# A change to a kernel

A Trainium2 kernel in raw Bass. Each change is traced through the code before it is run; then its result is given, and at the end why.

## The inputs

From the reference program:

~~~python
kernel_name = 'mk_vit_tower_postln_d1_tok_img1024_r4_8a078d'
~~~

The reference program's inputs, by name, type and shape:

~~~text
x: float32 [16, 3, 96, 96]
L0_tok_W: float32 [768, 256]
L0_attn_ln1_g: float32 [256]
L0_attn_ln1_b: float32 [256]
L0_attn_Wqkv: float32 [256, 768]
L0_attn_bqkv: float32 [768]
L0_attn_Wo: float32 [256, 256]
L0_attn_bo: float32 [256]
L0_attn_ln2_g: float32 [256]
L0_attn_ln2_b: float32 [256]
L0_attn_W1: float32 [256, 1024]
L0_attn_b1: float32 [1024]
L0_attn_W2: float32 [1024, 256]
L0_attn_b2: float32 [256]
L0_ffn_W1: float32 [8, 256, 1024]
L0_ffn_b1: float32 [8, 1024]
L0_ffn_W2: float32 [8, 1024, 256]
L0_ffn_b2: float32 [8, 256]
L0_ffn_Wr: float32 [256, 8]
L0_ffn_br: float32 [8]
~~~

## The kernel

This version passes the check below. Parts that the changes do not touch are left out, as marked.

~~~python
from contextlib import ExitStack
import numpy as np
import concourse.bass as bass
from concourse.bass import ds
from concourse import mybir
ALU = mybir.AluOpType
ACT = mybir.ActivationFunctionType
F32 = mybir.dt.float32
BF16 = mybir.dt.bfloat16
I32 = mybir.dt.int32
AX = mybir.AxisListType.X
P = 128
IMGS, SEQ, D, H, HD = 16, 36, 256, 16, 16
TOK = IMGS * SEQ
KT = D // P
TILES = [(t, min(P, TOK - t)) for t in range(0, TOK, P)]
NT = len(TILES)
PATCH_K = 3 * 16 * 16 // P
F = 1024
FT = F // P
E = 8
PAIRS = IMGS // 2
HG = 3
GROUPS = [(o, min(HG, H - o)) for o in range(0, H, HG)]
VW = HD + 1
HB = 3 * HG
OT_AT = 2 * HB * VW
HO = 2 * HB
CH = P
NCH = (TOK - E) // CH + E
EXP_W = KT * F + FT * D
EB_W = F + D
ROW_W = D + 2
EPS = 1e-5
NEG = -1e30
def const_layout():
    at, out = 0, {}
    for name, w in (("ident", P), ("headmask", 4), ("cos", NT * HD), ("sin", NT * HD), ("before", P), ("ones", P),
                    ("vmask", H * VW), ("causal", 8 * SEQ), ("id64", 64), ("valid", NT), ("tokno", NT), ("thr", E * NT),
                    ("upto", E * E), ("chunkno", NCH * E), ("eidx", E)):
        out[name] = (at, at + w)
        at += w
    return out, at
def shape_constants():
    lay, width = const_layout()
    c = np.zeros((P, width), np.float32)
    p = np.arange(P)
    def put(name, a):
        lo, hi = lay[name]
        c[:, lo:hi] = np.broadcast_to(a, (P,) + a.shape[1:]).reshape(P, hi - lo)
    put("ident", np.eye(P))
    put("headmask", ((p[:, None] % 64) // HD == np.arange(4)[None, :]).astype(np.float32))
    inv = 1.0 / 10000.0 ** (np.arange(0, HD, 2, dtype=np.float32) / np.float32(HD))
    pos = ((p[:, None] + P * np.arange(NT)[None, :]) % SEQ).astype(np.float32)
    ang = pos[:, :, None] * np.concatenate([inv, inv]).astype(np.float32)[None, None, :]
    sign = np.where(np.arange(HD) < HD // 2, -1.0, 1.0)
    put("cos", np.cos(ang))
    put("sin", np.sin(ang) * sign)
    put("before", (p[:, None] < p[None, :]).astype(np.float32))
    put("ones", np.ones((P, P)))
    vm = (p[:, None] // SEQ == np.arange(H)[None, :] % HG).astype(np.float32)
    put("vmask", np.repeat(vm, VW, axis=1))
    q = p % 64
    ca = np.where((q[:, None] < SEQ) & (np.arange(SEQ)[None, :] > q[:, None]), NEG, 0.0)
    put("causal", np.tile(ca, (1, 8)))
    put("id64", (q[:, None] == np.arange(64)[None, :]).astype(np.float32))
    put("valid", (p[:, None] + P * np.arange(NT)[None, :] < TOK).astype(np.float32))
    put("tokno", p[:, None] + P * np.arange(NT)[None, :] + 1.0)
    put("thr", np.tile(CH * np.arange(NT), E)[None, :])
# ... lines 70 to 73 left out
def tower(nc, xT_d, tokw_d, wqkv_d, wo_d, w1_d, w2_d, we_d, wr_d, rows_d, cols_d, eb_d, const_d, out_d):
    ctx = ExitStack()
    with ctx:
        def sb(name, shape, dt=F32):
            return ctx.enter_context(nc.sbuf_tensor(name, shape, dt))
        def sem(name):
            return ctx.enter_context(nc.semaphore(name))
        lay, cw = const_layout()
        const = sb("const", [P, cw])
        def cst(name):
            return const[:, lay[name][0]:lay[name][1]]
        ident = cst("ident")
        xs_dram = nc.dram_tensor("chunk_rows", [NCH * CH, ROW_W], F32, kind="Internal").ap()
        eb_dram = nc.dram_tensor("expert_bias_parts", [3, E * EB_W], BF16, kind="Internal").ap()
        v_dram = nc.dram_tensor("v_scratch", [TOK, D], F32, kind="Internal").ap()
        RES = 3
# ... lines 90 to 92 left out
        def carve(n):
            at[0] += n
            assert at[0] <= (E - RES) * EXP_W
            return early[:, at[0] - n:at[0]]
        vb = carve(IMGS * HO * VW).rearrange("p (i o c) -> p i o c", i=IMGS, o=HO)
        vrep = carve(IMGS * D).rearrange("p (i c) -> p i c", i=IMGS)
        tokw = carve(PATCH_K * D).rearrange("p (k n) -> p k n", k=PATCH_K)
        wqkv = carve(KT * 3 * D).rearrange("p (k n) -> p k n", k=KT)
# ... lines 101 to 120 left out
        XE_END = ROW_W + D + 2 * F
# ... lines 122 to 127 left out
        QTW = TOK + 32
# ... lines 129 to 131 left out
        pT = scr[:, 4800:4800 + 1536].rearrange("p (b g n) -> p b g n", b=2, g=len(GROUPS))
        on = scr[:, 6336:6336 + 2 * HO * HD].rearrange("p (b n) -> p b n", b=2)
        xe = scr[:, 0:ROW_W]
        xeT = scr[:, ROW_W:ROW_W + D].rearrange("p (k n) -> p k n", k=KT)
# ... lines 136 to 141 left out
        zero = pay[:, 0, :]
        est = sb("est", [P, 16])
        eti = sb("eti", [P, 1], I32)
        EBP = E * EB_W // P
        ebf = sb("ebf", [P, 3, EBP])
        ebp = sb("ebp", [P, 3, EBP], BF16)
        lg = sb("lg", [P, NT, E])
        lmax = sb("lmax", [P, NT])
        first = sb("first", [P, NT, E])
        gate = sb("gate", [P, NT])
        onehot = sb("onehot", [P, NT, E])
        onehotb = sb("onehotb", [P, NT, E], BF16)
        beforeb = sb("beforeb", [P, P], BF16)
        onesb = sb("onesb", [P, P], BF16)
        cnt = sb("cnt", [P, 4, E])
        tmp = sb("tmp", [P, NCH * E])
        meta = sb("meta", [P, NCH + 1])
        metai = sb("metai", [P, NCH + 1], I32)
        row = sb("row", [P, NT])
        rowi = sb("rowi", [P, NT], I32)
        mx = sb("mx", [P, 2, H])
        rinv = sb("rinv", [P, 2, HO])
        caus = sb("caus", [P, 8 * SEQ], BF16)
        id64 = sb("id64b", [P, 64], BF16)
        bank = [ctx.enter_context(nc.psum_tensor(f"bank{b}", [P, 512], F32)) for b in range(4)]
        bank45 = ctx.enter_context(nc.psum_tensor("bank45", [P, 1024], F32))
        bank += [bank45[:, 0:512], bank45[:, 512:1024]]
        bank67 = ctx.enter_context(nc.psum_tensor("bank67", [P, 1024], F32))
        bank += [bank67[:, 0:512], bank67[:, 512:1024]]
        xt_in = [sem(f"xt_in{k}") for k in range(PATCH_K)]
        const_in = sem("const_in")
        rows_in = sem("rows_in")
        wqkv_in = sem("wqkv_in")
        mlp_in = sem("mlp_in")
        vt_out = [sem(f"vt_out{i}") for i in range(NT)]
        vrep_in = sem("vrep_in")
        out_st = sem("out_st")
        tok_mm = sem("tok_mm")
        res_ready = sem("res_ready")
        dve = sem("dve")
        pl = sem("pl")
        nrm_ready = [sem(f"nrm_ready{l}") for l in range(3)]
        nT_mm = [sem(f"nT_mm{l}") for l in range(3)]
        nT_ready = [sem(f"nT_ready{l}") for l in range(3)]
        qk_mm = sem("qk_mm")
        v_mm = sem("v_mm")
        qk_ready = sem("qk_ready")
        ropec_ready = sem("ropec_ready")
        ropes_ready = sem("ropes_ready")
        rope_ready = sem("rope_ready")
        vt_ready = sem("vt_ready")
        qkT_mm = sem("qkT_mm")
        qT_ready = sem("qT_ready")
        km_ready = sem("km_ready")
        qpad_ready = sem("qpad_ready")
        mask_ready = sem("mask_ready")
        vb_ready = sem("vb_ready")
        score_mm = sem("score_mm")
        dif_ready = sem("dif_ready")
        prob_ready = sem("prob_ready")
        pT_mm = sem("pT_mm")
        pT_ready = sem("pT_ready")
        av_mm = sem("av_mm")
        on_ready = sem("on_ready")
        oT_mm = sem("oT_mm")
        oT_ready = sem("oT_ready")
        mid_ready = sem("mid_ready")
        wo_mm = sem("wo_mm")
        x2_ready = sem("x2_ready")
        hx_ready = sem("hx_ready")
        up_mm = sem("up_mm")
        hid_ready = sem("hid_ready")
        down_mm = sem("down_mm")
        x3_ready = sem("x3_ready")
        we_in = [sem(f"we_in{e}") for e in range(E)]
        eb_in = sem("eb_in")
        eb_split = sem("eb_split")
        ebp_out = sem("ebp_out")
        ebr_in = sem("ebr_in")
        zero_ready = sem("zero_ready")
        rows_cleared = sem("rows_cleared")
        bf_ready = sem("bf_ready")
        logit_mm = sem("logit_mm")
        shift_ready = sem("shift_ready")
        expl_ready = sem("expl_ready")
        onehot_ready = sem("onehot_ready")
        rank_mm = sem("rank_mm")
        stat_ready = sem("stat_ready")
        row_ready = sem("row_ready")
        pay_ready = sem("pay_ready")
        meta_ready = sem("meta_ready")
        xs_out = sem("xs_out")
        xe_in = sem("xe_in")
        xeT_mm = sem("xeT_mm")
        xeT_ready = sem("xeT_ready")
        eup_mm, eg_ready, egT_mm, egT_ready = ([sem(f"{name}{s}") for s in range(2)] for name in
                                               ("eup_mm", "eg_ready", "egT_mm", "egT_ready"))
        ey_mm = sem("ey_mm")
        xk_ready = sem("xk_ready")
        y_room = sem("y_room")
        eout_ready = sem("eout_ready")
        store_begun = sem("store_begun")
        eout_room = sem("eout_room")
        estep = [sem(f"estep{j}") for j in range(14)]
        block = ctx.enter_context(nc.Block())
        def inverse_root(eng, link, vh, y, a, b, var):
            link(eng.tensor_scalar(vh, var, EPS, -0.5, ALU.add, ALU.mult))
            link(eng.tensor_scalar(y.bitcast(I32), vh.bitcast(I32), -0.5, float(0x5F3759DF - 0x40400000),
                                   ALU.mult, ALU.add))
            for _ in range(3):
                if y.shape[1] == 1:
                    link(eng.scalar_tensor_tensor(out=b, in0=y, scalar=y, in1=vh, op0=ALU.mult, op1=ALU.mult))
                else:
                    link(eng.tensor_tensor(a, y, y, ALU.mult))
                    link(eng.tensor_tensor(b, a, vh, ALU.mult))
                link(eng.scalar_tensor_tensor(out=y, in0=b, scalar=1.5, in1=y, op0=ALU.add, op1=ALU.mult))
        def chunks_in_use(eng):
            eng.wait_ge(meta_ready, 2)
            return eng.value_load(metai[0:1, NCH:NCH + 1], min_val=1, max_val=NCH)
        @block.sync
        def _(sp):
            for k in range(PATCH_K):
                sp.dma_start(xT[:, k, :], xT_d[:, k, :]).then_inc(xt_in[k], 16)
                sp.dma_start(tokw[:, k, :], tokw_d[:, k, :]).then_inc(xt_in[k], 16)
            sp.dma_start(const[:, :], const_d).then_inc(const_in, 16)
            sp.dma_start(cols[:, :], cols_d).then_inc(const_in, 16)
            sp.dma_start(rows[:, :], rows_d.broadcast_to((P, 5 * D + E))).then_inc(rows_in, 16)
            sp.dma_start(wqkv[:, :, :], wqkv_d).then_inc(wqkv_in, 16)
            sp.dma_start(wo[:, :, :], wo_d).then_inc(mlp_in, 16)
            sp.dma_start(w1[:, :, :], w1_d).then_inc(mlp_in, 16)
            sp.dma_start(w2[:, :, :], w2_d).then_inc(mlp_in, 16)
            sp.dma_start(wr[:, :, :], wr_d).then_inc(mlp_in, 16)
            sp.dma_start(ebf[:, 0, :], eb_d).then_inc(eb_in, 16)
            sp.wait_ge(zero_ready, 1)
            sp.dma_start(xs_dram.rearrange("(c p) d -> p c d", p=CH),
                         zero.rearrange("p (o d) -> p o d", o=1).broadcast_to((P, NCH, ROW_W)))\
                .then_inc(rows_cleared, 16)
            for i, (t0, n) in enumerate(TILES):
                sp.wait_ge(vt_ready, i + 1)
                sp.dma_start(v_dram[t0:t0 + n, :], vt[0:n, i, :]).then_inc(vt_out[i], 16)
            for i in range(NT):
                sp.wait_ge(vt_out[i], 16)
            for j in range(HG):
                sp.dma_start(vrep[SEQ * j:SEQ * (j + 1), :, :],
                             v_dram.rearrange("(i k) c -> k i c", k=SEQ)).then_inc(vrep_in, 16)
            for e in range(RES):
                sp.dma_start(we[:, e * EXP_W:(e + 1) * EXP_W], we_d[e]).then_inc(we_in[e], 16)
            sp.wait_ge(eb_split, 3)
            sp.dma_start(eb_dram.rearrange("s (p c) -> p s c", p=P), ebp[:, :, :]).then_inc(ebp_out, 16)
            sp.wait_ge(av_mm, PAIRS)
            sp.wait_ge(ebp_out, 16)
            for e in range(RES, 6):
                sp.dma_start(we[:, e * EXP_W:(e + 1) * EXP_W], we_d[e]).then_inc(we_in[e], 16)
            sp.wait_ge(oT_ready, PAIRS)
            sp.dma_start(ebr, eb_dram).then_inc(ebr_in, 16)
            sp.wait_ge(down_mm, NT)
            sp.wait_ge(hx_ready, NT)
            for e in range(6, E):
                sp.dma_start(we[:, e * EXP_W:(e + 1) * EXP_W], we_d[e]).then_inc(we_in[e], 16)
            n_chunks = chunks_in_use(sp)
            sp.wait_ge(xs_out, 16 * NT)
            sp.dma_start(xe, xs_dram[0:CH, :]).then_inc(xe_in, 16)
            with sp.Fori(1, NCH) as c:
                with sp.If(c < n_chunks):
                    sp.wait_ge(xeT_mm, c)
                    sp.wait_ge(xk_ready, c)
                    sp.dma_start(xe, xs_dram[ds(c * CH, CH), :]).then_inc(xe_in, 16)
        @block.tensor
        def _(pe):
            def transpose_tile(l, i):
                t0, n = TILES[i]
                b = bank[(1 if l == 2 else 5) + i % 2]
                pe.wait_ge(nrm_ready[l], i + 1)
                if i >= 2:
                    pe.wait_ge(nT_ready[l], i - 1)
                for k in range(KT):
                    last = pe.transpose(b[:, k * P:k * P + n], nrm[l][0:n, i, k * P:(k + 1) * P], ident[0:n, 0:n])
                last.then_inc(nT_mm[l], 1)
            for k in range(PATCH_K):
                pe.wait_ge(xt_in[k], 32)
# ... lines 322 to 345 left out
            def turn_qk(i):
                t0, n = TILES[i]
                pe.wait_ge(rope_ready, i + 1)
                if i == 0:
                    pe.wait_ge(res_ready, NT)
                else:
                    pe.wait_ge(qT_ready, i)
                    pe.wait_ge(km_ready, i)
                for j in range(4):
                    last = pe.transpose(bank[4 + 3 * (j // 2)][:, (j % 2) * P:(j % 2) * P + n], ropec[0:n, i % 2, j * P:(j + 1) * P],
                                        ident[0:n, 0:n])
                last.then_inc(qkT_mm, 1)
# ... lines 358 to 366 left out
            def scores(p):
# ... lines 368 to 375 left out
                for half in range(2):
                    s = [bank[2 * (p % 2) + half][64 * im:64 * im + 64, :] for im in range(2)]
                    r = slice(64 * half, 64 * half + 64)
                    for im in range(2):
                        pe.matmul(s[im][:, 0:8 * SEQ], id64[r, :], caus[r, :], start=True, stop=False,
                                  skip_group_check=True)
                    for t in range(KT):
                        for im in range(2):
                            q0 = (2 * p + im) * SEQ
                            last = pe.matmul(s[im][:, t * 4 * SEQ:(t + 1) * 4 * SEQ], qT[r, t, q0:q0 + 64],
                                             km[r, t, :, q0:q0 + SEQ], start=False, stop=True, skip_group_check=True)
                last.then_inc(score_mm, 1)
            def turn_probs(p):
                pe.wait_ge(prob_ready, p + 1)
                if p >= 1:
                    pe.wait_ge(pT_ready, p)
                else:
                    pe.wait_ge(nT_ready[0], NT)
                for g, (o, nh) in enumerate(GROUPS):
                    last = pe.transpose(bank45[0:nh * SEQ, g * P:(g + 1) * P],
                                        prob[:, p % 2, o * SEQ:(o + nh) * SEQ], ident)
                last.then_inc(pT_mm, 1)
            def values(p):
                pe.wait_ge(pT_ready, p + 1)
                pe.wait_ge(vb_ready, p + 2)
                if p >= 1:
                    pe.wait_ge(on_ready, p)
                    pe.wait_ge(oT_ready, p)
                for g, (o, nh) in enumerate(GROUPS):
                    dst = bank[6 + g // 3][:, 0:2 * HB * VW].rearrange("p (i n) -> p i n", i=2)
                    last = pe.matmul(dst[:, :, (g % 3) * HG * VW:(g % 3 + 1) * HG * VW], pT[0:nh * SEQ, p % 2, g, :],
                                     vb[0:nh * SEQ, 2 * p:2 * p + 2, o:o + HG, :].rearrange("p i o c -> p i (o c)"),
                                     start=True, stop=True)
                last.then_inc(av_mm, 1)
            def turn_out(p):
                pe.wait_ge(on_ready, p + 1)
                for k in range(KT):
                    last = pe.transpose(bank[6 + k][:, OT_AT:OT_AT + P], on[:, p % 2, k * P:(k + 1) * P], ident)
                last.then_inc(oT_mm, 1)
            def out_proj(i):
                t0, n = TILES[i]
                if i == 0:
                    pe.wait_ge(mlp_in, 64)
                    pe.wait_ge(dif_ready, PAIRS)
                if i == 4:
                    pe.wait_ge(pT_ready, PAIRS)
                pe.wait_ge(oT_ready, -(-(t0 + n) // (2 * SEQ)))
                for k in range(KT):
                    last = pe.matmul(bank[i][0:n, 0:D], oT[:, k, t0:t0 + n], wo[:, k, :],
                                     start=(k == 0), stop=(k == KT - 1))
                last.then_inc(wo_mm, 1)
            for p in range(PAIRS + 3):
                if p < PAIRS:
                    scores(p)
                if 3 <= p:
                    turn_out(p - 3)
                if 1 <= p <= PAIRS:
                    turn_probs(p - 1)
                if 2 <= p <= PAIRS + 1:
                    values(p - 2)
                if p >= PAIRS:
                    out_proj(p - PAIRS)
            for i in range(3, NT):
                out_proj(i)
            HT = TOK // 2
            half_tiles = [-(-HT * (s + 1) // P) for s in range(2)]
            for s in range(2):
                for i in range(half_tiles[s - 1] if s else 0, half_tiles[s]):
                    transpose_tile(1, i)
                pe.wait_ge(nT_ready[1], half_tiles[s])
# ... lines 446 to 455 left out
            for i, (t0, n) in enumerate(TILES):
                pe.wait_ge(hid_ready, FT if t0 + n <= HT else 2 * FT)
                if i == 1:
                    pe.wait_ge(nT_ready[1], NT)
# ... lines 460 to 463 left out
            def logits(i):
                t0, n = TILES[i]
                pe.wait_ge(nT_ready[2], i + 1)
                for k in range(KT):
                    last = pe.matmul(bank[3][0:n, i * E:(i + 1) * E], nT[:, k, t0:t0 + n], wr[:, k, :],
                                     start=(k == 0), stop=(k == KT - 1))
                return last
# ... lines 471 to 478 left out
            for i in range(NT + 1):
                for j in range(min(i + 1, NT)):
                    last = pe.matmul(bank[4][:, i * E:(i + 1) * E], beforeb[:, :] if j == i else onesb[:, :],
                                     onehotb[:, j, :], start=(j == 0), stop=(j == min(i, NT - 1)))
            last.then_inc(rank_mm, 1)
            def turn_rows(c):
                pe.wait_ge(xe_in, 16 * (c + 1))
                for k in range(KT):
                    last = pe.transpose(bank[5][:, k * P:(k + 1) * P], xe[:, k * P:(k + 1) * P], ident)
                last.then_inc(xeT_mm, 1)
            def expert_up(c, e):
                pe.wait_ge(xeT_ready, c + 1)
                for s in range(2):
                    pe.matmul(bank[s][:, :], onesb[0:3, :], ebr[:, ds(e * EB_W + s * 512, 512)],
                              start=True, stop=False)
                    for k in range(KT):
                        last = pe.matmul(bank[s][:, :], xeT[:, k, :], we[:, ds(e * EXP_W + k * F + s * 512, 512)],
                                         start=False, stop=(k == KT - 1))
                    last.then_inc(eup_mm[s], 1)
            def turn_hidden(done):
                for s in range(2):
                    pe.wait_ge(eg_ready[s], done)
                    for j in range(4 * s, 4 * s + 4):
                        last = pe.transpose(bank[2 + s][:, (j % 4) * P:(j % 4 + 1) * P], eg[:, j * P:(j + 1) * P],
                                            ident)
                    last.then_inc(egT_mm[s], 1)
            def expert_down(done, e):
                pe.wait_ge(egT_ready[0], done)
                pe.wait_ge(y_room, done)
                pe.matmul(bank[6][:, 0:D], onesb[0:3, :], ebr[:, ds(e * EB_W + F, D)], start=True, stop=False)
                for j in range(FT):
                    if j == 4:
                        pe.wait_ge(egT_ready[1], done)
                    last = pe.matmul(bank[6][:, 0:D], egT[:, j, :], we[:, ds(e * EXP_W + KT * F + j * D, D)],
                                     start=False, stop=(j == FT - 1))
                last.then_inc(ey_mm, 1)
            n_chunks = chunks_in_use(pe)
            def expert_of(c):
                return pe.value_load(metai[0:1, ds(c, 1)], min_val=0, max_val=E - 1)
# ... lines 518 to 535 left out
        def _(v):
            count = [0]
            def link(ins):
                count[0] += 1
                ins.then_inc(dve, 1)
                v.wait_ge(dve, count[0])
            def stats(src, i):
                n = TILES[i][1]
                link(v.bn_stats(bst[0:n, i, :], src[0:n, i, :]))
                v.bn_aggr(mv[0:n, i, :], bst[0:n, i, :]).then_inc(stat_ready, 1)
            seen = [0]
            def normalise(l, src, lo, hi):
                seen[0] += hi - lo
                v.wait_ge(stat_ready, seen[0])
                vh, y, a, b = (nw[:, j, lo:hi] for j in range(4))
                inverse_root(v, link, vh, y, a, b, mv[:, lo:hi, 1])
                for i in range(lo, hi):
                    n = TILES[i][1]
                    v.tensor_scalar(nrm[l][0:n, i, 0:D], src[0:n, i, :], mv[0:n, i, 0:1], nw[0:n, 1, i:i + 1],
                                    ALU.subtract, ALU.mult).then_inc(nrm_ready[l], 1)
            def empty_qkv(i):
                t0, n = TILES[i]
# ... lines 558 to 568 left out
                if i >= 2:
                    v.wait_ge(rope_ready, i - 1)
                q4 = qk[0:n, i % 2, :].rearrange("p (h a c) -> p h a c", a=2, c=HD // 2)
                s4 = ropes[0:n, i % 2, :].rearrange("p (h a c) -> p h a c", a=2, c=HD // 2)
                sn = cst("sin")[0:n, i * HD:(i + 1) * HD].rearrange("p (o a c) -> p o a c", o=1, a=2)
                for a in range(2):
                    last = v.tensor_tensor(s4[:, :, a, :], q4[:, :, 1 - a, :],
                                           sn[:, :, a, :].broadcast_to((n, 2 * H, HD // 2)), ALU.mult)
                last.then_inc(ropes_ready, 1)
            def mask_keys(i):
                t0, n = TILES[i]
                v.wait_ge(qkT_mm, i + 1)
                for t in range(KT):
                    src = bank[7][:, t * P:t * P + n].rearrange("p (o n) -> p o n", o=1).broadcast_to((P, 4, n))
                    hm = cst("headmask").rearrange("p (h o) -> p h o", o=1).broadcast_to((P, 4, n))
                    last = v.tensor_tensor(km[:, t, :, t0:t0 + n], src, hm, ALU.mult)
                last.then_inc(km_ready, 1)
            link(v.memset(mv[:, :, :], 1.0))
# ... lines 587 to 597 left out
            def soft_in(p):
# ... lines 599 to 604 left out
                for half in range(2):
                    s = bank[2 * (p % 2) + half][:, 0:8 * SEQ].rearrange("p (h k) -> p h k", k=SEQ)
                    link(v.tensor_reduce(mx[:, p % 2, 8 * half:8 * half + 8], s, AX, ALU.max))
                for half in range(2):
                    s = bank[2 * (p % 2) + half][:, 0:8 * SEQ].rearrange("p (h k) -> p h k", k=SEQ)
                    m = mx[:, p % 2, 8 * half:8 * half + 8].rearrange("p (h o) -> p h o", o=1).broadcast_to((P, 8, SEQ))
                    d = dif[:, p % 2, half * 8 * SEQ:(half + 1) * 8 * SEQ].rearrange("p (h k) -> p h k", k=SEQ)
                    last = v.tensor_tensor(d, s, m, ALU.subtract)
                last.then_inc(dif_ready, 1)
            def soft_out(p):
                v.wait_ge(av_mm, p + 1)
                if p >= 2:
                    v.wait_ge(oT_mm, p - 1)
                o4 = bank67[:, :].rearrange("p (b n) -> p b n", b=2)[:, :, 0:2 * HB * VW]\
                    .rearrange("p b (i o c) -> p b i o c", i=2, c=VW)
                for im in range(2):
                    r = slice(64 * im, 64 * im + 64)
                    last = v.reciprocal(rinv[r, p % 2, :].rearrange("p (b h) -> p b h", b=2), o4[r, :, im, :, HD])
                link(last)
                for im in range(2):
                    r = slice(64 * im, 64 * im + 64)
                    for b in range(2):
                        last = v.tensor_tensor(
                            on[r, p % 2, b * HB * HD:(b + 1) * HB * HD].rearrange("p (o c) -> p o c", c=HD),
                            o4[r, b, im, :, 0:HD],
                            rinv[r, p % 2, b * HB:(b + 1) * HB].rearrange("p (h o) -> p h o", o=1)
                            .broadcast_to((64, HB, HD)), ALU.mult)
                last.then_inc(on_ready, 1)
            for p in range(PAIRS + 2):
                if p < PAIRS:
                    soft_in(p)
                if p >= 2:
                    soft_out(p - 2)
            for lo, hi in ((0, 3), (3, NT)):
                for i in range(lo, hi):
                    n = TILES[i][1]
                    v.wait_ge(wo_mm, i + 1)
# ... lines 642 to 644 left out
                    stats(x2, i)
                normalise(1, x2, lo, hi)
            v.wait_ge(rows_cleared, 16)
            for lo, hi in ((0, NT - 1), (NT - 1, NT)):
                for i in range(lo, hi):
                    n = TILES[i][1]
                    v.wait_ge(down_mm, i + 1)
                    v.wait_ge(hx_ready, i + 1)
                    link(v.tensor_tensor(mid[0:n, i, :], bank[(4 + i) % 8][0:n, 0:D], res[0:n, i, :], ALU.add))
                    stats(mid, i)
                normalise(2, mid, lo, hi)
            lgb = [P, NT, E]
            v.tensor_copy(pay[:, :, D + 1], cst("tokno")).then_inc(pay_ready, 1)
            v.wait_ge(logit_mm, 1)
            full = NT - 1
            last_n = TILES[full][1]
            br = rows[:, 5 * D:5 * D + E].rearrange("p (o e) -> p o e", o=1)
            link(v.tensor_tensor(lg[:, 0:full, :], bank[3][:, 0:full * E].rearrange("p (i e) -> p i e", e=E),
                                 br.broadcast_to((P, full, E)), ALU.add))
            link(v.tensor_tensor(lg[0:last_n, full, :], bank[3][0:last_n, full * E:NT * E], rows[0:last_n, 5 * D:],
                                 ALU.add))
            link(v.tensor_reduce(lmax[:, :], lg[:, :, :], AX, ALU.max))
            top = lmax[:, :].rearrange("p (i o) -> p i o", o=1).broadcast_to(lgb)
            link(v.tensor_tensor(first[:, :, :], lg[:, :, :], top, ALU.is_equal))
            v.tensor_tensor(lg[:, :, :], lg[:, :, :], top, ALU.subtract).then_inc(shift_ready, 1)
            eidx = cst("eidx").rearrange("p (o e) -> p o e", o=1).broadcast_to(lgb)
            link(v.scalar_tensor_tensor(out=first[:, :, :], in0=first[:, :, :], scalar=-float(E), in1=eidx,
                                        op0=ALU.mult, op1=ALU.add))
            link(v.tensor_reduce(row[:, :], first[:, :, :], AX, ALU.min))
            link(v.tensor_tensor(onehot[:, :, :], first[:, :, :],
                                 row[:, :].rearrange("p (i o) -> p i o", o=1).broadcast_to(lgb), ALU.is_equal))
            valid = cst("valid").rearrange("p (i o) -> p i o", o=1).broadcast_to(lgb)
            v.tensor_tensor(onehotb[:, :, :], onehot[:, :, :], valid, ALU.mult).then_inc(onehot_ready, 1)
            v.wait_ge(expl_ready, 1)
            link(v.tensor_reduce(gate[:, :], lg[:, :, :], AX, ALU.add))
# ... lines 680 to 684 left out
            t5 = tmp[:, 0:E * NT].rearrange("p (e j) -> p e j", e=E)
            link(v.tensor_tensor(t5, cnt[:, 0, :].rearrange("p (e o) -> p e o", o=1).broadcast_to((P, E, NT)),
                                 cst("thr").rearrange("p (e j) -> p e j", e=E), ALU.is_gt))
            link(v.tensor_reduce(cnt[:, 1, :], t5, AX, ALU.add))
            t8 = tmp[:, 0:E * E].rearrange("p (a b) -> p a b", a=E)
            link(v.tensor_tensor(t8, cnt[:, 1, :].rearrange("p (o e) -> p o e", o=1).broadcast_to((P, E, E)),
                                 cst("upto").rearrange("p (a b) -> p a b", a=E), ALU.mult))
            link(v.tensor_reduce(cnt[:, 2, :], t8, AX, ALU.add))
            link(v.tensor_tensor(cnt[:, 3, :], cnt[:, 2, :], cnt[:, 1, :], ALU.subtract))
            link(v.scalar_tensor_tensor(out=first[:, :, :],
                                        in0=cnt[:, 3, :].rearrange("p (o e) -> p o e", o=1).broadcast_to(lgb),
                                        scalar=float(CH), in1=ranks, op0=ALU.mult, op1=ALU.add))
            link(v.tensor_tensor(first[:, :, :], first[:, :, :], onehot[:, :, :], ALU.mult))
            link(v.tensor_reduce(row[:, :], first[:, :, :], AX, ALU.add))
            v.tensor_copy(rowi[:, :], row[:, :]).then_inc(row_ready, 1)
            tc = tmp[:, :].rearrange("p (c e) -> p c e", e=E)
            link(v.tensor_tensor(tc, cnt[:, 2, :].rearrange("p (o e) -> p o e", o=1).broadcast_to((P, NCH, E)),
                                 cst("chunkno").rearrange("p (c e) -> p c e", e=E), ALU.is_le))
            link(v.tensor_reduce(meta[:, 0:NCH], tc, AX, ALU.add))
            v.tensor_copy(metai[:, 0:NCH], meta[:, 0:NCH]).then_inc(meta_ready, 1)
            v.tensor_copy(metai[:, NCH:NCH + 1], cnt[:, 2, E - 1:E]).then_inc(meta_ready, 1)
            n_chunks = chunks_in_use(v)
            def keep_rows(c):
                v.wait_ge(xeT_mm, c + 1)
                v.tensor_copy(xeT[:, :, :].rearrange("p k n -> p (k n)"), bank[5][:, 0:2 * P]).then_inc(xeT_ready, 1)
                v.tensor_copy(xk[:, ds(((c + 1) % 4) * ROW_W, ROW_W)], xe).then_inc(xk_ready, 1)
            def keep_hidden(done):
                for s in range(2):
                    v.wait_ge(egT_mm[s], done)
                    v.tensor_copy(egT[:, 4 * s:4 * s + 4, :].rearrange("p k n -> p (k n)"), bank[2 + s][:, :])\
                        .then_inc(egT_ready[s], 1)
            def step(j, done, ins):
                ins.then_inc(estep[j], 1)
                v.wait_ge(estep[j], done)
            def finish(done):
                kept = (done % 4) * ROW_W
                at_step = [0]
                def link_step(ins):
                    step(at_step[0], done, ins)
                    at_step[0] += 1
                v.wait_ge(eout_room, done)
                v.wait_ge(ey_mm, done)
                v.scalar_tensor_tensor(out=ez, in0=bank[6][:, 0:D], scalar=xk[:, ds(kept + D, 1)],
                                       in1=xk[:, ds(kept, D)], op0=ALU.mult, op1=ALU.add).then_inc(y_room, 1)
                v.wait_ge(y_room, done + 1)
                link_step(v.bn_stats(est[:, 0:6], ez))
                v.tensor_scalar(est[:, 12:13], xk[:, ds(kept + D + 1, 1)], 0.0, 2.0 * TOK, ALU.is_equal, ALU.mult)
                link_step(v.bn_aggr(est[:, 6:8], est[:, 0:6]))
                inverse_root(v, link_step, est[:, 8:9], est[:, 9:10], est[:, 10:11], est[:, 11:12], est[:, 7:8])
                v.scalar_tensor_tensor(out=eti[:, :], in0=xk[:, ds(kept + D + 1, 1)], scalar=-1.0,
                                       in1=est[:, 12:13], op0=ALU.add, op1=ALU.add).then_inc(eout_ready, 1)
                v.tensor_scalar(eout, ez, est[:, 6:7], est[:, 9:10], ALU.subtract, ALU.mult).then_inc(eout_ready, 1)
            v.sem_inc(y_room, 1)
            v.sem_inc(eout_room, 1)
# ... lines 739 to 749 left out
        def _(a):
# ... lines 751 to 753 left out
            def affine_T(l, i, g, b):
                t0, n = TILES[i]
                a.wait_ge(nT_mm[l], i + 1)
                for k in range(KT):
                    last = a.activation(nT[:, k, t0:t0 + n], bank[5 + i % 2][:, k * P:k * P + n], ACT.Identity,
                                        scale=cols[:, g * KT + k:g * KT + k + 1],
                                        bias=cols[:, b * KT + k:b * KT + k + 1])
                last.then_inc(nT_ready[l], 1)
            def copy_qT(i):
                t0, n = TILES[i]
                a.wait_ge(qkT_mm, i + 1)
                a.activation(qT[:, :, t0:t0 + n], bank[4][:, 0:2 * P].rearrange("p (t n) -> p t n", t=KT)[:, :, 0:n],
                             ACT.Copy).then_inc(qT_ready, 1)
            a.wait_ge(const_in, 32)
            affine_T(0, 0, 0, 1)
            affine_T(0, 1, 0, 1)
            for i in range(NT):
                if i + 2 < NT:
                    affine_T(0, i + 2, 0, 1)
                if i >= 1:
                    copy_qT(i - 1)
            copy_qT(NT - 1)
            def exps(p):
                a.wait_ge(dif_ready, p + 1)
                if p == 0:
                    a.wait_ge(rope_ready, NT)
                    a.wait_ge(qkT_mm, NT)
                if p >= 2:
                    a.wait_ge(pT_mm, p - 1)
                a.activation(prob[:, p % 2, :], dif[:, p % 2, :], ACT.Exp, scale=float(HD) ** -0.5)\
                    .then_inc(prob_ready, 1)
            def copy_pT(p):
                a.wait_ge(pT_mm, p + 1)
                if p >= 2:
                    a.wait_ge(av_mm, p - 1)
                full = len(GROUPS) - 1
                a.activation(pT[0:HG * SEQ, p % 2, 0:full, :].rearrange("p g n -> p (g n)"),
                             bank45[0:HG * SEQ, 0:full * P], ACT.Copy)
                nh = GROUPS[full][1]
                a.activation(pT[0:nh * SEQ, p % 2, full, :], bank45[0:nh * SEQ, full * P:(full + 1) * P],
                             ACT.Copy).then_inc(pT_ready, 1)
            def copy_oT(p):
                a.wait_ge(oT_mm, p + 1)
                src = bank67[:, :].rearrange("p (t n) -> p t n", t=KT)[:, :, OT_AT:OT_AT + P]\
                    .rearrange("p t (i q) -> p t i q", i=2)[:, :, :, 0:SEQ]
                dst = oT[:, :, 2 * p * SEQ:(2 * p + 2) * SEQ].rearrange("p t (i q) -> p t i q", i=2)
                a.activation(dst, src, ACT.Copy).then_inc(oT_ready, 1)
            for p in range(PAIRS + 3):
                if p < PAIRS:
                    exps(p)
                if 1 <= p <= PAIRS:
                    copy_pT(p - 1)
                if p >= 3:
                    copy_oT(p - 3)
            HT = TOK // 2
            half_tiles = [-(-HT * (s + 1) // P) for s in range(2)]
            for i in range(half_tiles[0]):
                affine_T(1, i, 2, 3)
            for q in range(2 * FT):
                s, j = divmod(q, FT)
                if q == FT - 2:
                    for i in range(half_tiles[0], NT):
                        affine_T(1, i, 2, 3)
                a.wait_ge(up_mm, q + 1)
                a.activation(hidT[:, j, s * HT:(s + 1) * HT], bank[q % 4][:, 0:HT], ACT.Gelu,
                             bias=cols[:, 4 * KT + j:4 * KT + j + 1]).then_inc(hid_ready, 1)
            for i, (t0, n) in enumerate(TILES):
                a.wait_ge(nT_mm[2], i + 1)
                a.activation(nT[:, :, t0:t0 + n],
                             bank[1 + i % 2][:, 0:2 * P].rearrange("p (t n) -> p t n", t=KT)[:, :, 0:n], ACT.Copy)\
                    .then_inc(nT_ready[2], 1)
            a.wait_ge(shift_ready, 1)
            a.activation(lg[:, :, :], lg[:, :, :], ACT.Exp).then_inc(expl_ready, 1)
            n_chunks = chunks_in_use(a)
            def gelu(c):
                for s in range(2):
                    a.wait_ge(eup_mm[s], c + 1)
                    a.activation(eg[:, s * 512:(s + 1) * 512], bank[s][:, :], ACT.Gelu).then_inc(eg_ready[s], 1)
            gelu(0)
            with a.Fori(1, NCH) as c:
                with a.If(c < n_chunks):
                    gelu(c)
        @block.gpsimd
        def _(g):
            g.memset(zero, 0.0).then_inc(zero_ready, 1)
            g.wait_ge(const_in, 32)
            g.tensor_copy(beforeb[:, :], cst("before")).then_inc(bf_ready, 1)
            g.tensor_copy(onesb[:, :], cst("ones")).then_inc(bf_ready, 1)
            g.tensor_copy(caus[:, :], cst("causal")).then_inc(mask_ready, 1)
            g.tensor_copy(id64[:, :], cst("id64")).then_inc(mask_ready, 1)
            g.memset(qT[:, :, TOK:QTW], 0.0).then_inc(qpad_ready, 1)
            for i, (t0, n) in enumerate(TILES):
                g.wait_ge(qk_ready, i + 1)
                if i >= 2:
                    g.wait_ge(qkT_mm, i - 1)
                cs = cst("cos")[0:n, i * HD:(i + 1) * HD].rearrange("p (o c) -> p o c", o=1).broadcast_to((n, 2 * H, HD))
                g.tensor_tensor(ropec[0:n, i % 2, :].rearrange("p (h c) -> p h c", c=HD),
                                qk[0:n, i % 2, :].rearrange("p (h c) -> p h c", c=HD), cs, ALU.mult)\
                    .then_inc(ropec_ready, 1)
                g.wait_ge(ropec_ready, i + 1)
                g.wait_ge(ropes_ready, i + 1)
                g.tensor_tensor(ropec[0:n, i % 2, :], ropec[0:n, i % 2, :], ropes[0:n, i % 2, :],
                                ALU.add).then_inc(rope_ready, 1)
            g.wait_ge(eb_in, 16)
            for s in range(3):
                g.tensor_copy(ebp[:, s, :], ebf[:, s, :]).then_inc(eb_split, 1)
                g.wait_ge(eb_split, s + 1)
                if s < 2:
                    g.tensor_tensor(ebf[:, s + 1, :], ebf[:, s, :], ebp[:, s, :], ALU.subtract).then_inc(pl, 1)
                    g.wait_ge(pl, s + 1)
            R = HG * SEQ
            vm = cst("vmask")[0:R, :].rearrange("p (i o c) -> p i o c", i=1, c=VW)
            g.tensor_copy(vb[0:R, :, 0:H, HD], vm[:, :, :, HD].broadcast_to((R, IMGS, H))).then_inc(pl, 1)
            g.memset(vb[0:R, :, H:HO, 0:HD], 0.0)
            g.memset(vb[0:R, :, H:HO, HD], 1.0).then_inc(vb_ready, 1)
            g.wait_ge(vrep_in, 16 * HG)
            for p in range(PAIRS):
                src = vrep[0:R, 2 * p:2 * p + 2, :].rearrange("p i (o c) -> p i o c", c=HD)
                g.tensor_tensor(vb[0:R, 2 * p:2 * p + 2, 0:H, 0:HD], src, vm[:, :, :, 0:HD].broadcast_to((R, 2, H, HD)), ALU.mult)\
                    .then_inc(vb_ready, 1)
            for i, (t0, n) in enumerate(TILES):
                g.wait_ge(res_ready, i + 1)
                g.tensor_tensor(mid[0:n, i, :], res[0:n, i, :], rows[0:n, 3 * D:4 * D], ALU.add).then_inc(mid_ready, 1)
            for i, (t0, n) in enumerate(TILES):
                g.wait_ge(x2_ready, i + 1)
                g.tensor_tensor(res[0:n, i, :], res[0:n, i, :], x2[0:n, i, :], ALU.add).then_inc(pl, 1)
                g.wait_ge(pl, i + 4)
                g.tensor_tensor(res[0:n, i, :], res[0:n, i, :], rows[0:n, 4 * D:5 * D], ALU.add).then_inc(hx_ready, 1)
            g.wait_ge(row_ready, 1)
            g.wait_ge(pay_ready, 2)
            g.wait_ge(rows_cleared, 16)
            for i, (t0, n) in enumerate(TILES):
                g.indirect_dma_start(xs_dram, bass.IndirectOffsetOnAxis(rowi[0:n, i:i + 1], 0), pay[0:n, i, :], None)\
                    .then_inc(xs_out, 16)
            n_chunks = chunks_in_use(g)
            def store(done):
                g.wait_ge(eout_ready, 2 * done)
                g.sem_inc(store_begun, 1)
                g.indirect_dma_start(out_d, bass.IndirectOffsetOnAxis(eti[:, 0:1], 0), eout, None,
                                     bounds_check=TOK - 1, oob_is_err=False).then_inc(out_st, 16)
                g.wait_ge(out_st, 16 * done)
                g.sem_inc(eout_room, 1)
            store(1)
            with g.Fori(2, NCH + 1) as c:
                with g.If(c < n_chunks + 1):
                    store(c)
def kernel(x, L0_tok_W, L0_attn_ln1_g, L0_attn_ln1_b, L0_attn_Wqkv, L0_attn_bqkv, L0_attn_Wo, L0_attn_bo,
           L0_attn_ln2_g, L0_attn_ln2_b, L0_attn_W1, L0_attn_b1, L0_attn_W2, L0_attn_b2, L0_ffn_W1, L0_ffn_b1,
           L0_ffn_W2, L0_ffn_b2, L0_ffn_Wr, L0_ffn_br):
    import concourse.bacc as bacc
    from concourse.bass_utils import run_bass_kernel_spmd
    def on_partitions(w):
        w = np.asarray(w)
        return w.reshape(-1, P, w.shape[-1]).transpose(1, 0, 2)
    heads = [t * 8 + half * 4 + h4 for half in range(2) for t in range(2) for h4 in range(4)]
    slot_cols = np.concatenate([np.arange(h * HD, (h + 1) * HD) for h in heads])
    qkv_cols = np.concatenate([np.arange(2 * D), 2 * D + slot_cols])
    patches = np.asarray(x).reshape(IMGS, 3, 6, 16, 6, 16).transpose(0, 1, 3, 5, 2, 4).reshape(TOK, 3 * 256).T
    w1e, w2e = np.asarray(L0_ffn_W1), np.asarray(L0_ffn_W2)
    experts = np.concatenate([w1e.reshape(E, KT, P, F).transpose(0, 2, 1, 3).reshape(E, P, KT * F),
                              w2e.reshape(E, FT, P, D).transpose(0, 2, 1, 3).reshape(E, P, FT * D)], axis=2)
    rows = np.concatenate([np.asarray(L0_attn_bqkv)[qkv_cols], np.asarray(L0_attn_bo), np.asarray(L0_attn_b2),
# ... lines 916 to 927 left out
    args = [nc.dram_tensor(k + "_in", a.shape, F32, kind="ExternalInput").ap() for k, a in arrays.items()]
    out = nc.dram_tensor("out", (TOK, D), F32, kind="ExternalOutput").ap()
    tower(nc, *args, out)
    r = run_bass_kernel_spmd(nc, [{k + "_in": a for k, a in arrays.items()}], core_ids=[0])
    return r.results[0]["out"].reshape(IMGS, SEQ, D)
~~~

## The check

Each version is built for the chip and then run in the instruction-level simulator with its race detector on. The run must end, and the outputs must be finite and agree with the reference within bounds. A version can fail by a data race, a semaphore race, a deadlock, NaN or inf, wrong values, a read of memory that it has not written, or a refusal by the build. The simulator fills memory that was never written with NaN and refuses most reads of bytes that still belong to an earlier tile. The race detector takes semaphore waits and drains, with what follows from them, as order. Queue order serves between TensorE's matmuls and transposes, except in the row-tile case below; on another engine it does not order a compute instruction's write after an earlier compute instruction's read, whatever the distance. It also counts as data races, when nothing orders them, two engines on one PSUM bank and 32-partition quadrant, reads included; two matmuls from different row tiles of one tiling mode into one bank and quadrant; and two Pool instructions in which different Q7 cores both read or both write the same 16 partitions, the cores being counted from each operand's start partition. A wait on an engine's compute instruction covers its earlier compute instructions. Most reads of SBUF or PSUM bytes last written under another tensor's name are refused, padding included.

## Change 1, to the kernel above

~~~diff
--- before.py
+++ after.py
@@ -20,6 +20,7 @@
 FT = F // P
 E = 8
 PAIRS = IMGS // 2
+EARLY_IMGS = 2 * P // SEQ // 2 * 2
 HG = 3
 GROUPS = [(o, min(HG, H - o)) for o in range(0, H, HG)]
 VW = HD + 1
@@ -174,7 +175,7 @@
         wqkv_in = sem("wqkv_in")
         mlp_in = sem("mlp_in")
         vt_out = [sem(f"vt_out{i}") for i in range(NT)]
-        vrep_in = sem("vrep_in")
+        vrep_in = [sem(f"vrep_in{s}") for s in range(2)]
         out_st = sem("out_st")
         tok_mm = sem("tok_mm")
         res_ready = sem("res_ready")
@@ -279,11 +280,15 @@
             for i, (t0, n) in enumerate(TILES):
                 sp.wait_ge(vt_ready, i + 1)
                 sp.dma_start(v_dram[t0:t0 + n, :], vt[0:n, i, :]).then_inc(vt_out[i], 16)
-            for i in range(NT):
-                sp.wait_ge(vt_out[i], 16)
-            for j in range(HG):
-                sp.dma_start(vrep[SEQ * j:SEQ * (j + 1), :, :],
-                             v_dram.rearrange("(i k) c -> k i c", k=SEQ)).then_inc(vrep_in, 16)
+                if i in (2, NT - 1):
+                    part = 0 if i == 2 else 1
+                    lo, hi = (0, EARLY_IMGS) if part == 0 else (EARLY_IMGS, IMGS)
+                    for t in range(2) if part == 0 else range(2, NT):
+                        sp.wait_ge(vt_out[t], 16)
+                    for j in range(HG):
+                        sp.dma_start(vrep[SEQ * j:SEQ * (j + 1), lo:hi, :],
+                                     v_dram.rearrange("(i k) c -> k i c", k=SEQ)[:, lo:hi, :])\
+                            .then_inc(vrep_in[part], 16)
             for e in range(RES):
                 sp.dma_start(we[:, e * EXP_W:(e + 1) * EXP_W], we_d[e]).then_inc(we_in[e], 16)
             sp.wait_ge(eb_split, 3)
@@ -799,12 +804,12 @@
                 dst = oT[:, :, 2 * p * SEQ:(2 * p + 2) * SEQ].rearrange("p t (i q) -> p t i q", i=2)
                 a.activation(dst, src, ACT.Copy).then_inc(oT_ready, 1)
             for p in range(PAIRS + 3):
+                if p >= 3:
+                    copy_oT(p - 3)
+                if 1 <= p <= PAIRS:
+                    copy_pT(p - 1)
                 if p < PAIRS:
                     exps(p)
-                if 1 <= p <= PAIRS:
-                    copy_pT(p - 1)
-                if p >= 3:
-                    copy_oT(p - 3)
             HT = TOK // 2
             half_tiles = [-(-HT * (s + 1) // P) for s in range(2)]
             for i in range(half_tiles[0]):
@@ -854,6 +859,19 @@
                 g.wait_ge(ropes_ready, i + 1)
                 g.tensor_tensor(ropec[0:n, i % 2, :], ropec[0:n, i % 2, :], ropes[0:n, i % 2, :],
                                 ALU.add).then_inc(rope_ready, 1)
+            R = HG * SEQ
+            vm = cst("vmask")[0:R, :].rearrange("p (i o c) -> p i o c", i=1, c=VW)
+            g.tensor_copy(vb[0:R, :, 0:H, HD], vm[:, :, :, HD].broadcast_to((R, IMGS, H))).then_inc(pl, 1)
+            g.memset(vb[0:R, :, H:HO, 0:HD], 0.0)
+            g.memset(vb[0:R, :, H:HO, HD], 1.0).then_inc(vb_ready, 1)
+            for p in range(PAIRS):
+                if p == 0:
+                    g.wait_ge(vrep_in[0], 16 * HG)
+                if 2 * p == EARLY_IMGS:
+                    g.wait_ge(vrep_in[1], 16 * HG)
+                src = vrep[0:R, 2 * p:2 * p + 2, :].rearrange("p i (o c) -> p i o c", c=HD)
+                g.tensor_tensor(vb[0:R, 2 * p:2 * p + 2, 0:H, 0:HD], src, vm[:, :, :, 0:HD].broadcast_to((R, 2, H, HD)), ALU.mult)\
+                    .then_inc(vb_ready, 1)
             g.wait_ge(eb_in, 16)
             for s in range(3):
                 g.tensor_copy(ebp[:, s, :], ebf[:, s, :]).then_inc(eb_split, 1)
@@ -861,16 +879,6 @@
                 if s < 2:
                     g.tensor_tensor(ebf[:, s + 1, :], ebf[:, s, :], ebp[:, s, :], ALU.subtract).then_inc(pl, 1)
                     g.wait_ge(pl, s + 1)
-            R = HG * SEQ
-            vm = cst("vmask")[0:R, :].rearrange("p (i o c) -> p i o c", i=1, c=VW)
-            g.tensor_copy(vb[0:R, :, 0:H, HD], vm[:, :, :, HD].broadcast_to((R, IMGS, H))).then_inc(pl, 1)
-            g.memset(vb[0:R, :, H:HO, 0:HD], 0.0)
-            g.memset(vb[0:R, :, H:HO, HD], 1.0).then_inc(vb_ready, 1)
-            g.wait_ge(vrep_in, 16 * HG)
-            for p in range(PAIRS):
-                src = vrep[0:R, 2 * p:2 * p + 2, :].rearrange("p i (o c) -> p i o c", c=HD)
-                g.tensor_tensor(vb[0:R, 2 * p:2 * p + 2, 0:H, 0:HD], src, vm[:, :, :, 0:HD].broadcast_to((R, 2, H, HD)), ALU.mult)\
-                    .then_inc(vb_ready, 1)
             for i, (t0, n) in enumerate(TILES):
                 g.wait_ge(res_ready, i + 1)
                 g.tensor_tensor(mid[0:n, i, :], res[0:n, i, :], rows[0:n, 3 * D:4 * D], ALU.add).then_inc(mid_ready, 1)
~~~

### Trace

1. The hunks, in order.
- `EARLY_IMGS = 2 * P // SEQ // 2 * 2` is a new constant.
- `vrep_in` becomes a list of two semaphores.
- Sync: the `vrep` loads are split into images `0:EARLY_IMGS` and the rest, issued inside the `vt_out` loop. This touches `v_dram`, `vrep` and `vt_out`.
- ScalarE: the loop order becomes `copy_oT(p-3)`, `copy_pT(p-1)`, `exps(p)`.
- Pool: the `vb` block moves ahead of the `eb_in` split and waits on both `vrep_in` parts. This touches `vb`, `pl` and `vb_ready`. The old copy after the split is removed.

2. The constant. 2*128 = 256, 256//36 = 7, 7//2 = 3, times 2 gives 6. The early images are 0..5, tokens 0..215. `TILES` is (0,128), (128,128), (256,128), (384,128), (512,64), so NT = 5. Tokens 0..215 lie in tiles 0 and 1.

3. Does each `vrep` load wait for the rows it reads? At i=2 sync has stored tiles 0..2 and waits `vt_out[0]` and `vt_out[1]` at 16, then loads 0..215. Tile 2's store may be in flight, but it writes 256..383, disjoint. At i=4 the waits cover tiles 2, 3 and 4, and the load reads 216..575. Its tile 1 part, 216..255, was covered by the earlier wait on the same sequencer. Each full 16 means landed data, which is the completion rule in the Trainium skill's "DMA: Bandwidth & Descriptors". Every row is covered.

4. Consumers of `vrep`. Each part has three DMAs, 48 increments, and Pool waits `16 * HG` = 48, the full total of that semaphore. p=0..2 read images 0..5 after part 0. At p=3, `2 * p == EARLY_IMGS` is 6 == 6, so the part 1 wait stands before images 6 and 7; p=7 reads 14 and 15. The destination slice `[36j:36j+36, lo:hi, :]` and source `[:, lo:hi, :]` agree in shape. No other printed line uses `vrep_in`.

5. Can the Pool move deadlock? Pool now blocks on `vrep_in` before `eb_split`. Sync issues both `vrep` parts before its `sp.wait_ge(eb_split, 3)`, and the stores need only `vt_ready`, whose producer is not printed in full (`empty_qkv`). Rope for all five tiles still precedes the move on Pool, so qkv progress is unchanged. `we` loads 3..5 wait `av_mm` at PAIRS and come after `eb_split`; neither feeds `vb`. No cycle is visible.

6. The ScalarE reorder. At p=0 only `exps(0)` runs. At p=1 `copy_pT(0)` waits `pT_mm` 1, from `turn_probs(0)`, which needs `prob_ready` 1 from the previous trip. At p=5 `copy_oT(2)` waits `oT_mm` 3; TensorE's `turn_out(2)` needs `on_ready` 3, from `soft_out(2)`, which VectorE runs at its p=4 after `soft_in(4)`. `soft_out(2)` needs `av_mm` 3, from `values(2)` at TensorE's p=4, which needs `oT_ready` 2 from `copy_oT(1)` at ScalarE's p=4. Then `copy_pT(4)` needs `turn_probs(4)`, fed by `exps(4)`. Nothing here needs `exps(5)`. The last trips p=8..10 hold only copies. The waits in `scores` and `soft_in` are partly left out, so those cannot be settled; the printed ones all point backwards.

7. WAR hazards for the reordered copies: `copy_pT(p)` still waits `av_mm` p-1 before rewriting its slot, and `exps(p)` waits `pT_mm` p-1. The waits travel with the calls.

8. The moved `vb` writes. The copy writes column `HD` of heads 0..15, the memsets write heads 16 and 17, and the products write columns 0..15 of heads 0..15. The bytes are disjoint, all from partition 0 over 108 partitions, so each Q7 core keeps its own 16 partitions. `vb` and `vrep` are separate carves. `values(0)` waits `vb_ready` 2, meaning the memset plus product 0, unchanged.

9. The `pl` semaphore, whose increment moved with the block. Before, the split's subtracts gave `pl` 1 and 2 and the `vb` copy gave 3. Now the order is: `vb` copy gives 1, subtract s=0 gives 2, subtract s=1 gives 3. The split still says `g.wait_ge(pl, s + 1)`. At s=0 that is `pl >= 1`, and the `vb` copy has supplied it already. What then orders subtract 0 before its reader?

10. Follow it. At s=0, `g.tensor_copy(ebp[:, 0, :], ...)` gives `eb_split` 1, which is waited. Then `g.tensor_tensor(ebf[:, 1, :], ...)` writes `ebf[:, 1, :]`. The wait `pl >= 1` covers only the `vb` copy. At s=1, `g.tensor_copy(ebp[:, 1, :], ebf[:, 1, :])` reads those bytes immediately. `eb_split` holds 1 from an instruction before the subtract, so it gives no order either. After the s=1 copy, `eb_split >= 2` covers subtract 0 for later work. Subtract 1 then writes `ebf[:, 2, :]` and the wait is `pl >= 2`, supplied by subtract 0. The s=2 copy reads `ebf[:, 2, :]` with subtract 1 uncovered.

11. Does Pool queue order close it? Both instructions use partitions 0..127, so each core reads what the same core wrote, and the cross-core warning in the Trainium skill's "GPSIMD Engine Reference" does not apply directly. But the check takes only waits and drains as order, with queue order granted to TensorE alone. The read after write is unordered for it.

12. Is it a semaphore race instead? All three increments come from Pool in a fixed sequence, and value 1 is always the `vb` copy. No wait can be met by differing increments; it is simply met too early. Later `pl, i + 4` is still right: three increments precede, and the i=0 add gives 4.

13. Weighing. The `vrep` split closes, and so does the ScalarE reorder on printed lines. The stale `pl` thresholds leave `ebf[:, 1, :]` and `ebf[:, 2, :]` read without order after their subtracts, on every schedule. The forecast is a data race on `ebf`, met first at the s=1 copy; wrong values or a hang are much less likely.

Verdict before the run: it fails with a data race (chance of passing: 5 in 100).

### Result

The version failed with a data race.

~~~text
RaceCondition: Single-core race (core 0)
READ(ebf) without proper synchronization with prior op WRITE(ebf) which is Pool instruction #34, but this READ is only synchronized with Pool instructions through #33.
Prior Instruction I-2079 :  PL TensorTensor wait:S[eb_split]>=1 out=[dt.float32@ebf_set+80:[[240, 128], [1, 80]]] in=[dt.float32@ebf_set:[[240, 128], [1, 80]], dt.bfloat16@ebp_set:[[240, 128], [1, 80]]] op=AluOpType.subtract  update:S[pl]++1
Current Instruction I-2081 :  PL TensorCopy wait:S[pl]>=1 out=[dt.bfloat16@ebp_set+80:[[240, 128], [1, 80]]] in=[dt.float32@ebf_set+80:[[240, 128], [1, 80]]]  update:S[eb_split]++1
~~~

## Trying a fix

Steps 9 and 10 found this fault. The message's `pl` wait of 1 is met by the moved `vb` copy, so the subtract into `ebf`, Pool instruction #34, stays uncovered; coverage ends at #33. The split's thresholds must each count that extra increment.

~~~diff
--- before.py
+++ after.py
@@ -879,5 +879,5 @@
                 if s < 2:
                     g.tensor_tensor(ebf[:, s + 1, :], ebf[:, s, :], ebp[:, s, :], ALU.subtract).then_inc(pl, 1)
-                    g.wait_ge(pl, s + 1)
+                    g.wait_ge(pl, s + 2)
             for i, (t0, n) in enumerate(TILES):
                 g.wait_ge(res_ready, i + 1)
~~~

With `s + 2` the waits are for 2 and 3, which only the two subtracts can supply, so each `ebf` copy follows its writer. Three increments still precede the residual loop, so `pl, i + 4` holds. Pool had already passed both `vrep_in` waits when the race was reported, which favours the split loads. The remaining risk lies in the ScalarE reorder, where waits in the left-out lines of `scores` and `soft_in` cannot be checked. Chance of passing: 92 in 100.

The patched version passed the check.

The pass confirms the diagnosis in the simulator; the patched version was not run on a chip. The patch cures the fault: each wait now needs its own subtract, and no order beyond that of the original kernel is added. Nothing of the change is given up. The split `vrep` loads and the ScalarE order passed together with it, untested alone, so the forecast's doubt about the left-out waits showed no fault in this run.

## Why change 1 failed

The deciding rule is the check's: on Pool only waits and drains order a read after a write. Before the change the subtracts were the first two increments of `pl`, so `s + 1` counted exactly them.

The chip is unclear. Both instructions start at partition 0, so each Q7 core reads its own partitions. The Trainium skill's "GPSIMD Engine Reference" warns about different cores, and it counts a write as complete once its data has landed in SBUF, not when it is pushed.

The trace in hindsight. The forecast before the first run was right. Steps 9 and 10 decided it, and step 10 named the exact pair reported. Step 12's claim that `i + 4` stayed right holds, and the patched version keeps that line. Step 6 left the unseen waits of `scores` and `soft_in` open, and step 5 the unseen producer of `vt_ready`. The patched version passed with the split `vrep` loads and the ScalarE order unchanged, so in the simulator those neither hang nor race. Step 10's second pair, the s=2 copy after subtract 1, was not reported in the failing run; in the patched version `pl >= 3` orders it.

To carry over. When a block that increments a counting semaphore is moved past waits on that same semaphore, recount which instruction supplies each threshold, since an unchanged final total hides waits that are met too early.
